# A change to a kernel

A Trainium2 kernel in raw Bass. Each change is traced through the code before it is run; then its result is given, and at the end why.

## The inputs

From the reference program:

~~~python
kernel_name = 'mk_decoder_postln_d2_seqx_r8_53abc7'
~~~

The reference program's inputs, by name, type and shape:

~~~text
x: float32 [32, 64, 256]
ctx_2048: float32 [32, 64, 256]
L0_attn_Wq: float32 [256, 256]
L0_attn_Wk: float32 [256, 256]
L0_attn_Wv: float32 [256, 256]
L0_attn_Wo: float32 [256, 256]
L0_attn_gamma: float32 [16]
L0_attn_beta: float32 [16]
L0_xattn_q_w: float32 [256, 256]
L0_xattn_q_b: float32 [256]
L0_xattn_k_w: float32 [256, 256]
L0_xattn_k_b: float32 [256]
L0_xattn_v_w: float32 [256, 256]
L0_xattn_v_b: float32 [256]
L0_xattn_k_img_w: float32 [256, 256]
L0_xattn_k_img_b: float32 [256]
L0_xattn_v_img_w: float32 [256, 256]
L0_xattn_v_img_b: float32 [256]
L0_xattn_o_w: float32 [256, 256]
L0_xattn_o_b: float32 [256]
L0_xattn_norm_q_w: float32 [256]
L0_xattn_norm_k_w: float32 [256]
L0_xattn_norm_k_img_w: float32 [256]
L0_ffn_Wg: float32 [16, 256]
L0_ffn_W1: float32 [16, 176, 256]
L0_ffn_W3: float32 [16, 176, 256]
L0_ffn_W2: float32 [16, 256, 176]
L0_ffn_Ws1: float32 [352, 256]
L0_ffn_Ws3: float32 [352, 256]
L0_ffn_Ws2: float32 [256, 352]
L1_attn_Wq: float32 [256, 256]
L1_attn_Wk: float32 [256, 64]
L1_attn_Wv: float32 [256, 64]
L1_attn_Wo: float32 [256, 256]
L1_xattn_Wq: float32 [256, 256]
L1_xattn_Wk: float32 [256, 256]
L1_xattn_Wv: float32 [256, 256]
L1_ffn_rw1: float32 [256, 128]
L1_ffn_rw2: float32 [128, 8]
L1_ffn_w1: float32 [8, 256, 1024]
L1_ffn_b1: float32 [8, 1024]
L1_ffn_w2: float32 [8, 1024, 256]
L1_ffn_b2: float32 [8, 256]
~~~

## The kernel

This version passes the check below. Parts that the changes do not touch are left out, as marked.

~~~python
import concourse.bass as bass
from concourse import mybir
from contextlib import ExitStack
import numpy as np
import itertools
F32 = mybir.dt.float32
BF16 = mybir.dt.bfloat16
U32 = mybir.dt.uint32
ACT = mybir.ActivationFunctionType
ALU = mybir.AluOpType
AX = mybir.AxisListType.X
BATCH, SEQ, DIM = 32, 64, 256
TOKENS = BATCH * SEQ
P = 128
# ... lines 15 to 17 left out
GTOK = TG * P
# ... lines 19 to 28 left out
NEG = -1.0e30
HS, SC = SHARED * I0, 3
class Steps:
    def __init__(self, sem, k=0):
        self.sem, self.k = sem, k
    def __call__(self, engine, instruction):
        self.k += 1
        instruction.then_inc(self.sem, 1)
        engine.wait_ge(self.sem, self.k)
    def link(self, engine, _, instruction):
        self(engine, instruction)
def heads(ap, h):
    return ap.rearrange("p (h d) -> p h d", h=h)
def product(nc, dst, stills, movings):
    n = len(stills)
    for i in range(n):
        last = nc.tensor.matmul(dst, stills[i], movings[i], start=i == 0, stop=i == n - 1)
    return last
def chunks(x, t):
    return [x[:, m, t * P:(t + 1) * P] for m in range(KC)]
class Count:
    def __init__(self, es, nc, name, per=1, step=1, counted=None):
        self.per, self.step = per, step
        self.sem, self.base = (counted.sem, counted.base + counted.total) if counted else (
            es.enter_context(nc.semaphore(name)), 0)
        self.total = PAIRS * per * step
    def at(self, i, k=0):
        return self.base + (i * self.per + k + 1) * self.step
class Banks:
    def __init__(self, es, nc, name, banks, uses):
        self.banks, self.uses = banks, uses
        self.place = {use: i for i, (use, _) in enumerate(uses)}
        assert len(self.place) == len(uses)
        self.full = es.enter_context(nc.semaphore(name + "full"))
        self.emptied = {e: es.enter_context(nc.semaphore(name + "emptied" + e)) for e in "AD"}
        self.next = 0
    def bank(self, use):
        return self.banks[self.place[use] % len(self.banks)]
    def done(self, i):
        engine = self.uses[i][1]
        return self.emptied[engine], sum(e == engine for _, e in self.uses[:i + 1])
    def before_fill(self, pe, use):
        i = self.place[use]
        assert i == self.next, (use, self.uses[self.next])
        self.next += 1
        if i >= len(self.banks):
            pe.wait_ge(*self.done(i - len(self.banks)))
    def wait_full(self, engine, use):
        engine.wait_ge(self.full, self.place[use] + 1)
    def wait_emptied(self, engine, use):
        engine.wait_ge(*self.done(self.place[use]))
def busy(nc, bank, block, n, blocks=4):
    dst = bank[:, 0:blocks * P].rearrange("p (c k) -> p c k", k=P)
    for _ in range(n):
        nc.tensor.matmul(dst, block, block.unsqueeze(1).broadcast_to([P, blocks, P]), start=True, stop=True)
PAIRS = TILES // 2
PTOK = 2 * P
RG = 4
def pair_tiles(p):
    return slice(2 * p, 2 * p + 2)
def row_scores(nc, S, still, moving, pair_in_group):
    for t in range(2):
        for m in range(KC):
            for r in range(RG):
                rows = slice(32 * r, 32 * r + 32)
                at = (2 * t + m) * P
                for s in range(PER):
                    seq = (2 * pair_in_group + t) * PER + s
                    last = nc.tensor.matmul(S[r][s * SEQ:(s + 1) * SEQ, at:at + P],
                                            still(rows, m, t, s), moving(rows, m, seq), start=True, stop=True)
    return last
def layer0(nc, es, io, fx):
    PJ, SB, OB = fx.PJ, fx.SB, fx.OB
    X, XTA = fx.X, fx.XT
    ROUNDS = PAIRS + 2
    def inputs_of(g):
        return {name: [(name, g, i) for i in range(n)] for name, n in
                (("la_q", 2), ("la_k", 2), ("la_var", 1), ("la_v", 2), ("xa_k", 2), ("xa_ks", 1), ("xa_kb", 1),
                 ("xa_v", 2))}
    fill = {(i, s): [] for i in range(-1, ROUNDS) for s in range(4)}
# ... lines 109 to 122 stand in the diff
            fill[i + 1, 2] += n["xa_ks"]
            fill[i + 1, 3] += n["xa_kb"] + n["xa_v"]
    kv_tiles = iter(("kv", t, 0) for t in range(TILES))
    among = {0: ("la_v", 0, 0)}
    for g in range(1, GROUPS):
        front, among[g] = next(kv_tiles), next(kv_tiles)
        fill[2 * (g - 1), 2] = [front] + fill[2 * (g - 1), 2] + [among[g]]
    KV_EARLY = 2 * (GROUPS - 1)
    for i, counts in ((PAIRS - 2, (2, 1, 1, 1)), (PAIRS - 1, (2, 1, 1, 1)), (PAIRS, (0, 0, 0, 0))):
        for s, n in enumerate(counts):
            fill[i, s] += [next(kv_tiles) for _ in range(n)]
    raw_chunks = iter(range(2 * SC))
    for i, counts in ((PAIRS, (2, 1, 1, 1)), (PAIRS + 1, (1, 0, 0, 0))):
        for s, n in enumerate(counts):
            fill[i, s] += [("up", c % SC, c // SC) for c in itertools.islice(raw_chunks, n)]
    def context_at(p):
        return 16 * (p // 2 + 1 + (p % 2 == 0))
    emptier = {"kv": "A", "up": "A", "la_q": "A", "la_k": "A", "la_var": "D", "la_v": "D", "xa_k": "A", "xa_ks": "D", "xa_kb": "A",
               "xa_v": "D", "la_otr": "A", "la_out": "D", "xa_xtr": "A", "xa_q": "A", "xa_qs": "D", "xa_otr": "A",
               "xa_out": "D", "r_xtr": "A", "r_logit": "D"}
    def la(i):
        return i < PAIRS
    def xa(i):
        return 0 <= i - 1 < PAIRS
    def router(i):
        return 0 <= i - 2 < PAIRS
    uses = list(fill[-1, 0])
    for i in range(ROUNDS):
        uses += fill[i, 0]
        uses += [("r_xtr", i - 2)] * router(i)
        uses += fill[i, 1]
        uses += [("la_otr", i)] * la(i)
        uses += [("r_logit", i - 2)] * router(i)
        uses += [("la_out", i)] * la(i)
        uses += fill[i, 2]
        uses += fill[i, 3]
        uses += [("xa_xtr", i)] * la(i)
        uses += [("xa_otr", i - 1)] * xa(i)
        uses += [("xa_q", i)] * la(i)
        uses += [("xa_out", i - 1)] * xa(i)
        uses += [("xa_qs", i)] * la(i)
    pj = Banks(es, nc, "l0_pj_", PJ, [(u, emptier[u[0]]) for u in uses])
    def sem(name):
        return es.enter_context(nc.semaphore("l0_" + name))
    def count(name, per=1, step=1):
        return Count(es, nc, "l0_" + name, per, step)
    idle = sem("idle")
    fold, folded, zeroed, ld_w, ld_n = sem("fold"), sem("folded"), sem("zeroed"), sem("ld_w"), sem("ld_n")
    ld_x, ld_xt, ld_c = (count(n, step=16) for n in ("ld_x", "ld_xt", "ld_c"))
    ls_full, xs_full, pt_full = count("ls_full"), count("xs_full"), count("pt_full", RG)
    ls_used, xs_used, pt_used = count("ls_used", RG), count("xs_used", RG), count("pt_used", RG)
    lw_ready, xw_ready = count("lw_ready", RG), count("xw_ready", RG)
    lo_full, lo_done, xo_full, xo_done = (count(n, 2) for n in ("lo_full", "lo_done", "xo_full", "xo_done"))
    fx.first_counts = {"pt_full": pt_full, "pt_used": pt_used, "lo_full": lo_full, "lo_done": lo_done,
                       "xo_full": xo_full, "xo_done": xo_done}
    ln1_done, ln2_done = count("ln1_done", 2), count("ln2_done", 2)
    ln1_stats, ln2_stats, ln1_root, ln2_root = (count(n) for n in ("ln1_stats", "ln2_stats", "ln1_root", "ln2_root"))
    biased, q_root, k_root, kx_full = count("biased"), count("q_root"), count("k_root"), count("kx_full")
    WLOADS, NLOADS = 4 * 16, 13 * 16
    with ExitStack() as mem:
        def sb(name, shape):
            return mem.enter_context(nc.sbuf_tensor("l0_" + name, shape, F32))
        wqk, wv = sb("wqk", [P, KC, 2 * DIM]), sb("wv", [P, KC, DIM])
        wo, wg = sb("wo", [P, KC, DIM]), sb("wg", [P, KC, E0])
        xwq, xwk, xwv, xwo = (sb("xw" + n, [P, KC, DIM]) for n in "qkvo")
        centre, gcentre = sb("centre", [P, P]), sb("gcentre", [P, P])
        gb, cols = sb("gb", [P, 2]), sb("cols", [P, 4, KC])
        par, cbp, parn = sb("par", [P, 2]), sb("cbp", [P, 3]), sb("parn", [P, KC, 2])
        vb, ob = sb("vb", [P, P]), sb("ob", [P, DIM])
        XTIN, CT = fx.inputs[:, 0], fx.inputs[:, 1]
        QM, KL = sb("QM", [P, 2, KC, GSEQ, 2, SEQ]), sb("KL", [P, 2, KC, GTOK])
        KX, V, V2 = (sb("KX", [P, 2, KC, GSEQ, 2, SEQ]), sb("V", [P, 2, TG, H16, 2 * 17]),
                     sb("V2", [P, 2, TG, PER, 8, 2 * 17]))
        SQ, SQK = fx.raw[:, 0:2 * KC], sb("SQK", [P, KC, GTOK])
        KR, RKB = fx.raw[:, 2 * KC:], sb("RKB", [P, GTOK])
        dq, tk, rk2 = sb("dq", [P, 2, TG, H16]), sb("tk", [P, TG, H16]), sb("rk2", [P, TG, H16])
        ks = sb("ks", [P, TG])
        W, WX, WT = sb("W", [P, RG, 4 * P]), sb("WX", [P, RG, 4 * P]), sb("WT", [P, RG, 4, P])
        O, OT, O2, OT2 = sb("O", [P, 2, DIM]), sb("OT", [P, KC, PTOK]), sb("O2", [P, 2, DIM]), sb("OT2", [P, KC, PTOK])
        XT = sb("XT", [P, KC, PTOK])
# ... lines 203 to 207 left out
        def kv_staged(t):
            return (XTA[:, t % 2, TOKENS - GTOK:] if t < KV_EARLY else SQK[:, t % 2, :])
        wnat = SQ.rearrange("p (n m) o -> p n m o", n=2)[:, :, :, 0:DIM]
        vecs = KR.rearrange("p m (v d) -> p (m v) d", d=DIM)
        with nc.Block() as block:
            @block.sync
            def _(sp):
# ... lines 215 to 253 left out
                for name, g, n in [use for i in range(-1, ROUNDS) for s in range(4) for use in fill[i, s]]:
                    use = name, g, n
                    if name == "kv":
                        pj.wait_emptied(sp, use)
                        sp.dma_start(fx.kv[g * P:(g + 1) * P, :], kv_staged(g)).then_inc(fx.kv_kept[g % 2], 16)
                        if g % 2 and g // 2 + 2 < PAIRS:
                            context(g // 2 + 2)
                    elif use == ("la_v", g, 1) and g + 1 < GROUPS:
                        pj.wait_full(sp, use)
                        load_channels(g + 1)
                    elif use == ("xa_v", g, 1):
                        pj.wait_full(sp, use)
                        if g + 1 < GROUPS:
                            load_context(g + 1)
                            if g == 0:
                                sp.wait_ge(fx.ready, fx.READY)
                                zero(fx.xs, fx.slots_zeroed, fx.NS0)
                            elif g == 1:
                                zero(fx.ys, fx.slots_zeroed, fx.NS0)
                            else:
                                zero(fx.xs1, fx.slots_zeroed1, fx.NS1)
                                zero(fx.ys1, fx.slots_zeroed1, fx.NS1)
                        else:
                            shared_weights()
                for b in range(2):
                    sp.wait_ge(fx.kv_kept[b], 16 * TILES // 2)
            @block.gpsimd
            def _(pool):
                nc.gpsimd.memset(V[:], 0.0).then_inc(zeroed, 1)
                nc.gpsimd.memset(V2[:], 0.0).then_inc(zeroed, 1)
                pool.wait_ge(zeroed, 2)
                for b in range(2):
                    for a in range(2):
                        half = slice(a * SEQ, (a + 1) * SEQ)
                        last = nc.gpsimd.memset(V2[half, b, :, :, :, a * 17 + 16:a * 17 + 17].rearrange(
                            "p t s j o -> p (t s) j o"), 1.0)
                last.then_inc(zeroed, 1)
                own = fx.pool_steps
                def root(dst, src, eps, done):
                    own(pool, nc.gpsimd.tensor_scalar(dst, src, eps, None, ALU.add))
                    nc.gpsimd.tensor_tensor(dst, dst, fx.neghalf[:, 0:1].broadcast_to([P, 2]), ALU.pow).then_inc(done.sem, 1)
                def norm_root(p, n, stats, done):
                    pool.wait_ge(stats.sem, stats.at(p))
                    root(rs[:, n], mv[:, n, :, 1], EPS_LN, done)
                def keys(g):
                    pj.wait_emptied(pool, ("xa_kb", g, 0))
                    own(pool, nc.gpsimd.tensor_tensor(KR, KR, RKB[:].unsqueeze(1).broadcast_to([P, KC, GTOK]),
                                                      ALU.mult))
                    for m in range(KC):
                        for a in range(2):
                            last = nc.gpsimd.tensor_scalar(
                                KX[:, g % 2, m, :, a, :], KR[:, m, :].rearrange("p (s k) -> p s k", s=GSEQ),
                                parn[:, m, a:a + 1], 1.0, ALU.mult, ALU.mult)
                    last.then_inc(kx_full.sem, 1)
                pool.wait_ge(fx.ready, fx.READY)
                pool.wait_ge(ld_n, NLOADS)
                pool.wait_ge(folded, 5)
                for i in range(ROUNDS):
                    if i == PAIRS - 2:
                        pj.wait_full(pool, ("xa_v", GROUPS - 1, 1))
                        nc.gpsimd.memset(fx.S13[:, :, :, HS:], 0.0)
                        nc.gpsimd.memset(fx.S2[:, SC - 1, :], 0.0).then_inc(fx.padded, 1)
                    if la(i):
                        norm_root(i, 0, ln1_stats, ln1_root)
                    for s in range(4):
                        for name, g, _ in fill[i, s]:
                            if name == "xa_ks":
                                pj.wait_emptied(pool, (name, g, 0))
                                nc.gpsimd.tensor_tensor(ks[:], ks[:], fx.neghalf[:, 0:1].broadcast_to([P, TG]),
                                                        ALU.pow).then_inc(k_root.sem, 1)
                            elif name == "xa_kb":
                                keys(g)
                    if la(i):
                        pj.wait_full(pool, ("xa_xtr", i))
                        nc.gpsimd.tensor_tensor(X[:, pair_tiles(i), :], X[:, pair_tiles(i), :],
                                                ob[:].unsqueeze(1).broadcast_to([P, 2, DIM]),
                                                ALU.add).then_inc(biased.sem, 1)
                        pj.wait_emptied(pool, ("xa_qs", i))
                        nc.gpsimd.tensor_tensor(qs[:, i % 2], qs[:, i % 2], fx.neghalf[:, 0:1].broadcast_to([P, 2]),
                                                ALU.pow).then_inc(q_root.sem, 1)
                    if xa(i):
                        norm_root(i - 1, 1, ln2_stats, ln2_root)
# ... lines 336 to 341 stand in the diff
                    for use in fill[i, s]:
                        name, g, m = use
                        if (use in among.values()) != later:
                            continue
                        if name == "kv":
                            pj.wait_full(act, use)
                            if g >= 2:
                                act.wait_ge(fx.kv_kept[g % 2], 16 * (g // 2))
                            if g == KV_EARLY:
                                pj.wait_full(act, ("xa_ks", GROUPS - 1, 0))
                            nc.scalar.activation(kv_staged(g), pj.bank(use)[:], ACT.Copy).then_inc(pj.emptied["A"], 1)
                        elif name == "up":
                            pj.wait_full(act, use)
                            if (g, m) == (0, 0):
                                pj.wait_emptied(act, ("la_var", GROUPS - 1, 0))
                                act.wait_ge(kx_full.sem, kx_full.at(GROUPS - 1))
                            nc.scalar.activation(fx.raw[:, m * SC + g, :], pj.bank(use)[:], ACT.Copy).then_inc(
                                pj.emptied["A"], 1)
                        elif name == "la_q":
                            pj.wait_full(act, use)
                            nc.scalar.activation(SQ[:, m, :], pj.bank(use)[:], ACT.Square, bias=cbp[:, 2:3])
                            for a in range(2):
                                last = nc.scalar.activation(
                                    QM[:, g % 2, m, :, a, :], pj.bank(use)[:].rearrange("p (s q) -> p s q", s=GSEQ),
                                    ACT.Identity, bias=cbp[:, a:a + 1], scale=par[:, a:a + 1])
                            last.then_inc(pj.emptied["A"], 1)
                        elif name == "la_k":
                            pj.wait_full(act, use)
                            nc.scalar.activation(SQ[:, KC + m, :], pj.bank(use)[:], ACT.Square, bias=cbp[:, 2:3])
                            nc.scalar.activation(KL[:, g % 2, m, :], pj.bank(use)[:], ACT.Identity,
                                                 bias=cbp[:, 2:3]).then_inc(pj.emptied["A"], 1)
                        elif name == "xa_k":
                            pj.wait_full(act, use)
                            if g:
                                act.wait_ge(kx_full.sem, kx_full.at(g - 1))
                            nc.scalar.activation(SQK[:, m, :], pj.bank(use)[:], ACT.Square, bias=cols[:, 1, m:m + 1])
                            nc.scalar.activation(KR[:, m, :], pj.bank(use)[:], ACT.Identity,
                                                 bias=cols[:, 1, m:m + 1]).then_inc(pj.emptied["A"], 1)
                        elif name == "xa_kb":
                            pj.wait_full(act, use)
                            nc.scalar.activation(RKB[:], pj.bank(use)[:], ACT.Copy).then_inc(pj.emptied["A"], 1)
                def turned_pair(use, dst):
                    pj.wait_full(act, use)
                    nc.scalar.activation(dst.rearrange("p m (t q) -> p t m q", t=2),
                                         pj.bank(use)[:].rearrange("p (t m q) -> p t m q", t=2, m=KC),
                                         ACT.Copy).then_inc(pj.emptied["A"], 1)
                def exps(j, which):
                    act.wait_ge(q_root.sem, q_root.at(j))
                    for r in which:
                        act.wait_ge(xs_used.sem, xs_used.at(j, r))
                        for t in range(2):
                            part = WX[:, r, t * PTOK:(t + 1) * PTOK]
                            last = nc.scalar.activation(part, part, ACT.Exp, scale=qs[:, j % 2, t:t + 1])
                        last.then_inc(xw_ready.sem, 1)
                inputs(-1, 0)
                for i in range(ROUNDS):
                    j = i - 1
                    if la(i):
                        for r in range(RG):
                            act.wait_ge(ls_used.sem, ls_used.at(i, r))
                            nc.scalar.activation(W[:, r], W[:, r], ACT.Square).then_inc(lw_ready.sem, 1)
                    inputs(i, 0)
                    if router(i):
                        turned_pair(("r_xtr", i - 2), XTA[:, :, (i - 2) * PTOK:(i - 1) * PTOK])
                    if xa(i):
                        exps(j, (0, 1))
                    inputs(i, 1)
                    if la(i):
                        use = ("la_otr", i)
                        pj.wait_full(act, use)
                        nc.scalar.activation(OT[:].rearrange("p a (c q) -> p c a q", c=2 * PER),
                                             pj.bank(use)[:].rearrange("p (c a q) -> p c a q", c=2 * PER, a=2),
                                             ACT.Copy).then_inc(pj.emptied["A"], 1)
                    inputs(i, 2)
                    if xa(i):
                        exps(j, (2, 3))
                        for r in range(RG):
                            act.wait_ge(pt_full.sem, pt_full.at(j, r))
                            nc.scalar.activation(WT[:, r].rearrange("p c q -> p (c q)"), SB[r][:],
                                                 ACT.Copy).then_inc(pt_used.sem, 1)
# ... lines 422 to 427 left out
                    if la(i):
                        use = ("xa_q", i)
                        pj.wait_full(act, use)
                        for m in range(KC):
                            got = pj.bank(use)[:, m * PTOK:(m + 1) * PTOK]
                            nc.scalar.activation(SQQ[:, m, :], got, ACT.Square, bias=cols[:, 0, m:m + 1])
# ... lines 434 to 436 left out
            def _(dve):
                own = fx.dve_steps
                nc.vector.memset(O[:, 0, 0:P], 1.0).then_inc(idle, 1)
# ... lines 440 to 460 left out
                def inputs(i, s):
                    for use in fill[i, s]:
                        name, g, n = use
                        if name not in ("la_var", "la_v", "xa_ks", "xa_v"):
# ... lines 465 to 467 left out
                        if name == "la_var":
# ... lines 469 to 474 left out
                        elif name == "la_v":
# ... lines 476 to 516 left out
                    pj.wait_emptied(dve, use)
                    for t in range(2):
                        last = nc.vector.bn_stats(st[:, n, t, :], X[:, 2 * p + t, :])
                    own(dve, last)
                    for t in range(2):
                        last = nc.vector.bn_aggr(mv[:, n, t, :], st[:, n, t, :])
                    last.then_inc(stats.sem, 1)
                def apply(p, n, rooted, done):
                    dve.wait_ge(rooted.sem, rooted.at(p))
                    for t in range(2):
                        x = X[:, 2 * p + t, :]
                        nc.vector.tensor_scalar(x, x, mv[:, n, t, 0:1], rs[:, n, t:t + 1], ALU.subtract,
                                                ALU.mult).then_inc(done.sem, 1)
                def softmax(j, which):
                    for r in which:
                        if r == 0:
                            dve.wait_ge(xs_full.sem, xs_full.at(j))
                        src = SB[r][:].rearrange("p (c k) -> p c k", k=SEQ)
                        own(dve, nc.vector.tensor_reduce(mx[:, r], src, AX, ALU.max))
                        nc.vector.tensor_tensor(WX[:, r].rearrange("p (c k) -> p c k", k=SEQ), src,
                                                mx[:, r].unsqueeze(2).broadcast_to([P, 8, SEQ]),
                                                ALU.subtract).then_inc(xs_used.sem, 1)
                inputs(-1, 0)
                for i in range(ROUNDS):
                    j = i - 1
                    if la(i):
                        dve.wait_ge(ls_full.sem, ls_full.at(i))
                        for r in range(RG):
                            nc.vector.tensor_tensor(W[:, r].rearrange("p (c q) -> p c q", q=SEQ),
                                                    SB[r][:].rearrange("p (c q) -> p c q", q=SEQ),
                                                    fx.cmask[:].unsqueeze(1).broadcast_to([P, 8, SEQ]),
                                                    ALU.mult).then_inc(ls_used.sem, 1)
                    inputs(i, 0)
                    if xa(i):
                        softmax(j, (0, 1))
                    if la(i):
                        g = i // 2
                        outputs(i, lo_full, lo_done, lambda t: O[:, t, :].rearrange("p (s j d) -> p j s d", s=2, d=16),
                                lambda t: dq[:, g % 2, 2 * (i % 2) + t].rearrange("p (j s) -> p j s", s=2))
                    inputs(i, 1)
                    if xa(i):
                        softmax(j, (2, 3))
                    if router(i):
                        use = ("r_logit", i - 2)
                        pj.wait_full(dve, use)
                        nc.vector.tensor_copy(fx.LG[:, pair_tiles(i - 2), :], pj.bank(use)[:, 0:2 * E0].rearrange(
                            "p (t e) -> p t e", t=2)).then_inc(pj.emptied["D"], 1)
                    if la(i):
                        if i % 2 == 0:
                            dve.wait_ge(ld_x.sem, ld_x.at(i // 2))
                        moments(("la_out", i), i, 0, ln1_stats)
                    inputs(i, 2)
                    if la(i):
                        apply(i, 0, ln1_root, ln1_done)
                    inputs(i, 3)
                    if xa(i):
                        outputs(j, xo_full, xo_done, lambda t: O2[:, t, :].rearrange("p (j s d) -> p j s d", s=2, d=16),
                                None)
                        dve.wait_ge(biased.sem, biased.at(j))
                        moments(("xa_out", j), j, 1, ln2_stats)
                    if la(i):
                        use = ("xa_qs", i)
                        pj.wait_full(dve, use)
                        nc.vector.tensor_scalar(qs[:, i % 2], pj.bank(use)[:, 0:2], DIM * EPS_RMS, None,
                                                ALU.add).then_inc(pj.emptied["D"], 1)
                    if xa(i):
                        apply(j, 1, ln2_root, ln2_done)
            @block.tensor
            def _(pe):
                pe.wait_ge(idle, 1)
                busy(nc, PJ[0], O[:, 0, 0:P], 3)
                pe.wait_ge(fx.ready, fx.READY)
                pe.wait_ge(ld_w, WLOADS)
                nc.tensor.matmul(OB[0][:, 0:1], centre[:], gb[:, 1:2], start=True, stop=True)
                busy(nc, PJ[0], O[:, 0, 0:P], 2)
                pe.wait_ge(folded, 1)
                for n in range(2):
                    for i in range(KC):
                        for m in range(KC):
                            last = nc.tensor.matmul(SB[2 * n + i][:, m * P:(m + 1) * P],
# ... lines 597 to 603 stand in the diff
                        at = (2 * v + m) * SEQ
# ... lines 605 to 611 stand in the diff
                    for s in range(PER):
                        for m in range(KC):
                            for a in range(2):
                                at = t * H16 + 8 * m + s
                                tok = slice(t * P + s * SEQ, t * P + (s + 1) * SEQ)
                                nc.tensor.matmul(bank[a * SEQ:(a + 1) * SEQ, at:at + 7:2], SQ[:, m, tok],
                                                 fx.hm16[:, a:8:2], start=True, stop=True)
                    for m in range(KC):
                        at = 4 * H16 + t * H16 + 8 * m
                        last = nc.tensor.matmul(bank[:, at:at + 8], SQ[:, KC + m, t * P:(t + 1) * P],
                                                fx.hm16[:], start=True, stop=True)
                    return last
                def keys_and_values(use):
                    t = use[1]
                    pe.wait_ge(fx.ld_kc[t // 2 % 2], context_at(t // 2))
                    return product(nc, pj.bank(use)[:], chunks(KC_T[:, t // 2 % 2], t % 2), [kvw[:, m, :] for m in range(KC)])
                def values(use):
                    _, g, n = use
                    for t in range(2):
                        last = product(nc, pj.bank(use)[:, t * DIM:(t + 1) * DIM], chunks(XTIN, 2 * n + t),
                                       [wv[:, m, :] for m in range(KC)])
                    return last
                def variance_steps(g, step):
                    pj.wait_emptied(pe, ("la_k", g, 1))
                    pj.before_fill(pe, ("la_var", g, 0))
                    for t in range(TG):
                        step(t)
                        last = variances(g, t)
                        if t == 1:
                            pj.before_fill(pe, among[g])
                            (values if g == 0 else keys_and_values)(among[g])
                    last.then_inc(pj.full, 2)
                def inputs(i, s):
                    for use in fill[i, s]:
                        name, g, n = use
                        if use in among.values():
                            continue
                        if name == "la_var":
                            variance_steps(g, lambda t: None)
                            continue
                        pj.before_fill(pe, use)
                        bank = pj.bank(use)
                        if name == "kv":
                            last = keys_and_values(use)
                        elif name == "up":
                            if (g, n) == (0, 0):
                                pe.wait_ge(fx.ld_sh, 8 * 16)
                                pj.wait_emptied(pe, ("r_xtr", 1))
                            last = product(nc, bank[:], [fx.S13[:, m, n, g * P:(g + 1) * P] for m in range(KC)],
                                           [XTA[:, m, 0:GTOK] for m in range(KC)])
                        elif name in ("la_q", "la_k"):
                            if use == ("la_q", g, 0):
                                pe.wait_ge(ld_xt.sem, ld_xt.at(g))
                            at = (DIM if name == "la_k" else 0) + n * P
                            last = product(nc, bank[:], [wqk[:, m, at:at + P] for m in range(KC)],
                                           [XTIN[:, m, :] for m in range(KC)])
                        elif name == "la_v":
                            last = values(use)
                        elif name == "xa_k":
                            if n == 0:
                                pe.wait_ge(ld_c.sem, ld_c.at(g))
                            last = product(nc, bank[:], [xwk[:, m, n * P:(n + 1) * P] for m in range(KC)],
                                           [CT[:, m, :] for m in range(KC)])
                        elif name == "xa_ks":
                            pj.wait_emptied(pe, ("xa_k", g, 1))
                            for t in range(TG):
                                last = product(nc, bank[:, t:t + 1], chunks(SQK, t), [fx.ones[:, 0:1]] * KC)
                        elif name == "xa_kb":
                            pe.wait_ge(k_root.sem, k_root.at(g))
                            for t in range(TG):
                                last = nc.tensor.matmul(bank[:, t * P:(t + 1) * P], ks[:, t:t + 1].broadcast_to([P, P]),
                                                        fx.ident[:], start=True, stop=True)
                        else:
                            for t in range(2):
                                for s in range(PER):
                                    tok = slice((2 * n + t) * P + s * SEQ, (2 * n + t) * P + (s + 1) * SEQ)
                                    at = (2 * t + s) * P
                                    for m in range(KC):
                                        for a in range(2):
                                            last = nc.tensor.matmul(bank[a * SEQ:(a + 1) * SEQ, at:at + P],
# ... lines 692 to 707 left out
                for i in range(ROUNDS):
                    j = i - 1
                    g, gx = i // 2, j // 2
                    if la(i):
                        pj.wait_emptied(pe, ("la_k", g, 1))
# ... lines 713 to 730 left out
                    if la(i):
                        pe.wait_ge(lw_ready.sem, lw_ready.at(i, RG - 1))
                        pj.wait_emptied(pe, ("la_v", g, 1))
# ... lines 734 to 745 left out
                    if la(i):
                        pe.wait_ge(lo_done.sem, lo_done.at(i, 1))
                        turn_pair(("la_otr", i), O)
# ... lines 749 to 765 left out
                    beside = xa(i) and any(u[0] == "la_var" for u in fill[i, 2])
                    if beside:
                        front, (_, g_next, _), _ = fill[i, 2]
# ... lines 769 to 807 left out
                    if la(i):
# ... lines 809 to 811 left out
                        for t in range(2):
                            last = product(nc, pj.bank(use)[:, t:t + 1], chunks(SQQ, t), [fx.ones[:, 0:1]] * KC)
                        last.then_inc(pj.full, 1)
I32 = mybir.dt.int32
class Route:
# ... lines 817 to 833 left out
        self.need, self.key, self.exp, self.rank, self.after = (sb(n, [P, 1]) for n in
                                                                ("need", "key", "exp", "rank", "after"))
# ... lines 836 to 849 left out
    def on_pe(self, nc, pe, before, ones, rank_bank, total_bank):
# ... lines 851 to 854 left out
        nc.tensor.matmul(total_bank[:, 0:n], ones[:], flat, start=True, stop=True).then_inc(self.counted, 1)
# ... lines 856 to 935 left out
    def order_on_dve(self, nc, dve, slot_no, ident, tile_row, key_bank, table_bank, fill=None, fills=((), ())):
# ... lines 937 to 958 left out
        for i in fills[0]:
            fill(i)
# ... lines 961 to 967 left out
        for i in fills[1]:
            fill(i)
        dve.wait_ge(self.counted, 3)
        v.tensor_copy(self.table[:].rearrange("p i n -> p (i n)"), table_bank[:, 0:3 * n]).then_inc(self.placed, 1)
    def order_on_pe(self, nc, pe, ones, key_bank, table_bank, between=None):
        pe.wait_ge(self.steps.sem, self.key_step)
        nc.tensor.matmul(key_bank[:, 0:P], ones[:], self.diag[:], start=True, stop=True).then_inc(self.counted, 1)
# ... lines 975 to 977 left out
        nc.tensor.matmul(table_bank[:, 0:3 * self.slot_tiles], ones[:], self.vals[:].rearrange("p i n -> p (i n)"),
                         start=True, stop=True).then_inc(self.counted, 1)
    def ready_on_dve(self, nc, dve, ident, req_bank, ready_bank, ahead, fill=None, fills=((), ())):
# ... lines 981 to 994 left out
        for i in fills[0]:
            fill(i)
# ... lines 997 to 1001 left out
        for i in fills[1]:
            fill(i)
        dve.wait_ge(self.counted, 5)
        v.tensor_copy(self.ready[:], ready_bank[:, 0:TILES]).then_inc(self.placed, 1)
    def ready_on_pe(self, nc, pe, ones, ident, req_bank, ready_bank, between=None):
# ... lines 1007 to 1011 left out
        nc.tensor.matmul(ready_bank[:, 0:TILES], ones[0:TILES, :], self.diag[0:TILES, 0:TILES],
                         start=True, stop=True).then_inc(self.counted, 1)
PEEL = 7
def tile_pipeline(engine, step, n, visits=(), done=0):
# ... lines 1016 to 1034 left out
def add_rows(nc, pool, fx, t, own, fetch=None):
# ... lines 1036 to 1078 left out
def moe0(nc, es, io, fx):
# ... lines 1080 to 1083 left out
    with ExitStack() as mem:
# ... lines 1085 to 1098 left out
        BT, BH, BU, BY = fx.PJ, fx.SB[0:2], fx.SB[2:4], fx.OB
# ... lines 1100 to 1111 left out
        with nc.Block() as block:
# ... lines 1113 to 1311 left out
            def _(pe):
# ... lines 1313 to 1335 left out
                r.on_pe(nc, pe, fx.before, fx.ones, BH[0], BH[1])
                shared_up(2, (1, 2))
                r.order_on_pe(nc, pe, fx.ones, BU[0], BU[1], lambda: shared_down(1))
                shared_up(3, (0,))
                r.ready_on_pe(nc, pe, fx.ones, fx.ident, BU[0], BU[1], lambda: shared_up(3, (1,)))
# ... lines 1341 to 1379 left out
                busy(nc, BH[0], fx.ones[:], 4)
# ... lines 1381 to 1384 left out
                busy(nc, BH[0], fx.ones[:], 2)
# ... lines 1386 to 1390 left out
                busy(nc, BH[0], fx.ones[:], 5)
def layer1(nc, es, io, fx):
    PJ, SB, OB, X = fx.PJ, fx.SB, fx.OB, fx.X
    ROUNDS = range(-1, PAIRS + 2)
# ... lines 1395 to 1413 left out
    pj = Banks(es, nc, "l1_pj_", PJ, [(u, "D" if u[0] in ("sa_k", "sa_v", "sa_out", "xb_out", "xb_q", "r1_logit") else "A") for u in uses])
# ... lines 1415 to 1424 left out
        count(n, fx.first_counts[n].per, counted=fx.first_counts[n]) for n in (
            "pt_full", "pt_used", "lo_full", "lo_done", "xo_full", "xo_done"))
# ... lines 1427 to 1434 left out
    with ExitStack() as mem:
# ... lines 1436 to 1447 left out
        O2, O, OT = sb("O2", [P, 2, DIM]), fx.GA[:, 1, 0:2], fx.GA[:, 1, 2:4]
        OT2 = sb("OT2", [P, 2, 2, PER, SEQ])
        SQ, SQK = sb("SQ", [P, 2, DIM]), sb("SQK", [P, 2, DIM])
# ... lines 1451 to 1461 left out
        with nc.Block() as block:
# ... lines 1463 to 1526 left out
            def _(act):
# ... lines 1528 to 1542 left out
                for i in ROUNDS:
# ... lines 1544 to 1561 left out
                    if has(i):
                        act.wait_ge(fx.ld_kc[i % 2], kv_at(i))
                        nc.scalar.activation(SQK[:], KV[:, i % 2, 0], ACT.Square).then_inc(k_squared.sem, 1)
# ... lines 1565 to 1604 left out
                    if has(i):
# ... lines 1606 to 1618 left out
                        nc.scalar.activation(SQ[:], pj.bank(use)[:].rearrange("p (t d) -> p t d", t=2),
                                             ACT.Square).then_inc(q_squared.sem, 1)
            @block.vector
            def _(dve):
# ... lines 1623 to 1662 left out
                own_order = O.rearrange("p t (n s d) -> p t n s d", s=2, d=D16)
# ... lines 1664 to 1668 left out
                for i in ROUNDS:
# ... lines 1670 to 1689 left out
                    if has(i):
                        dve.wait_ge(k_squared.sem, k_squared.at(i))
                        head_sums(1, SQK, k_summed)
# ... lines 1693 to 1736 left out
                    if has(i):
                        dve.wait_ge(q_squared.sem, q_squared.at(i))
                        dve.wait_ge(k_summed.sem, k_summed.at(i))
                        head_sums(0, SQ, q_summed)
# ... lines 1741 to 1746 left out
            def _(pe):
# ... lines 1748 to 1776 left out
                for i in ROUNDS:
# ... lines 1778 to 1801 left out
                    if has(j):
                        if last_rounds:
                            busy(nc, SB[0], fx.ones[:], 4)
                        pj.wait_emptied(pe, ("xb_q", j))
                        turn_pair(("xb_qtr", j), QN)
                    if last_rounds:
                        busy(nc, SB[0], fx.ones[:], 1, 2)
# ... lines 1809 to 1819 left out
                    if last_rounds:
                        busy(nc, SB[0], fx.ones[:], 1, 2)
# ... lines 1822 to 1833 left out
                    if last_rounds:
                        busy(nc, SB[0], fx.ones[:], 1, 2 if has(j) else 4)
# ... lines 1836 to 1882 left out
                    if last_rounds:
                        busy(nc, OB[0], fx.ones[:], 1, 2)
# ... lines 1885 to 1890 left out
                    if has(i):
                        pe.wait_ge(lo_done.sem, lo_done.at(i, 1))
                        turn_pair(("sa_otr", i), O)
                    if last_rounds:
                        busy(nc, OB[0], fx.ones[:], 1, 2)
# ... lines 1896 to 1901 left out
                    if has(j):
                        if last_rounds:
                            busy(nc, OB[0], fx.ones[:], 1, 2)
# ... lines 1905 to 1922 left out
                busy(nc, OB[0], fx.ones[:], 1, 2)
# ... lines 1924 to 1930 left out
def moe1(nc, es, io, fx):
# ... lines 1932 to 1935 left out
    with ExitStack() as mem:
# ... lines 1937 to 1940 left out
        X = fx.X
# ... lines 1942 to 1950 left out
        GA = sb("GA", [P, TILES, TOP1, DIM])
        used, term = sb("used", [P, TOP1, E1]), sb("term", [P, TILES, E1])
        st, mv, rs = sb("st", [P, TILES, 6]), sb("mv", [P, TILES, 2]), sb("rs", [P, TILES])
        BT, BU, BH, BY = fx.PJ, fx.SB[0:2], fx.SB[2:4], fx.OB
# ... lines 1955 to 1971 left out
        with nc.Block() as block:
# ... lines 1973 to 2185 left out
            def _(pe):
                pe.sem_inc(t_full, 4)
                pe.sem_inc(h_gelu, 2)
                r.on_pe(nc, pe, fx.before, fx.ones, BH[0], BH[1])
                nc.tensor.matmul(BY[0][:, 0:TOP1 * TILES * E1], fx.ones[:], r.hot[:].rearrange("p k t e -> p (k t e)"),
                                 start=True, stop=True).then_inc(used_full, 1)
                r.order_on_pe(nc, pe, fx.ones, BT[0], BT[1])
                r.ready_on_pe(nc, pe, fx.ones, fx.ident, BU[0], BU[1])
# ... lines 2194 to 2252 left out
                busy(nc, BH[0], fx.ones[:], 5)
                rows(0, 0)
                rows(1, 1)
                busy(nc, BH[0], fx.ones[:], 2)
# ... lines 2257 to 2265 left out
def decoder(nc, io):
    es = ExitStack()
    with es:
        fx = Fixed()
# ... lines 2270 to 2272 left out
        fx.PJ, fx.SB, fx.OB = banks[0:2], banks[2:6], banks[6:8]
        fx.ident, fx.ones = sb("ident", [P, P]), sb("ones", [P, P])
        fx.cmask = sb("cmask", [P, SEQ])
        fx.cneg = sb("cneg", [P, SEQ])
        fx.hm16 = sb("hm16", [P, 8])
        fx.hm8 = sb("hm8", [P, 16])
        fx.neghalf, fx.epsln, fx.epsrms = sb("neghalf", [P, 1]), sb("epsln", [P, 1]), sb("epsrms", [P, 1])
        fx.NS0 = (TOKENS * TOP0 + E0 * (P - 1)) // P
        fx.NS1 = (TOKENS * TOP1 + E1 * (P - 1)) // P
        rows = fx.NS0 * P
        fx.xs, fx.ys = (nc.dram_tensor(n, (rows, DIM), F32).ap() for n in ("xs", "ys"))
        fx.xs1, fx.ys1 = (nc.dram_tensor(n, (rows, DIM), F32).ap() for n, rows in
                          (("xs1", fx.NS1 * P), ("ys1", fx.NS1 * P)))
        fx.kv = nc.dram_tensor("kv", (TOKENS, 2 * DIM), F32).ap()
        fx.kv_kept, fx.ld_kc = ([es.enter_context(nc.semaphore(f"{n}{b}")) for b in range(2)] for n in ("kv_kept", "ld_kc"))
        fx.tri = sb("tri", [P, NGRP, NGRP])
        fx.last_first = sb("last_first", [P, E0])
        fx.before = sb("before", [P, P])
        fx.thresholds = sb("thresholds", [P, TILES])
        fx.tile_row = sb("tile_row", list(io["tile_row"].shape))
        fx.slot_no = sb("slot_no", [P, 2])
        fx.dve_steps, fx.pool_steps = (Steps(es.enter_context(nc.semaphore(n))) for n in ("dve_steps", "pool_steps"))
        fx.slots_zeroed = es.enter_context(nc.semaphore("slots_zeroed"))
        fx.slots_zeroed1 = es.enter_context(nc.semaphore("slots_zeroed1"))
        fx.LG1 = sb("LG1", [P, TILES, E1])
        early = es.enter_context(ExitStack())
        fx.raw = early.enter_context(nc.sbuf_tensor("raw", [P, 2 * SC, GTOK], F32, side="right"))
        fx.zeros, fx.LG = (early.enter_context(nc.sbuf_tensor(n, shape, F32, side="right")) for n, shape in (
            ("zeros", [P, DIM]), ("LG", [P, TILES, E0])))
        fx.inputs, fx.S2 = (early.enter_context(nc.sbuf_tensor(n, shape, F32, side="right")) for n, shape in (
            ("inputs", [P, 2, KC, GTOK]), ("S2", [P, SC, DIM])))
        fx.S13 = fx.inputs[:].rearrange("p a m t -> p (a m t)")[:, 0:KC * 2 * SC * P].rearrange(
            "p (m i h) -> p m i h", m=KC, i=2)
        fx.HT = fx.inputs[:].rearrange("p a m t -> p (a m t)")[:, KC * 2 * SC * P:].rearrange(
            "p (b c t) -> p b c t", b=2, c=2)
        fx.padded, fx.ld_sh = (es.enter_context(nc.semaphore(n)) for n in ("padded", "ld_sh"))
        (fx.pos0, fx.wt0), (fx.pos1, fx.wt1) = (
            (es.enter_context(nc.sbuf_tensor(n + "pos", [P, TILES, k], U32)), sb(n + "wt", [P, TILES, k]))
            for n, k in (("r0_", TOP0), ("r1_", TOP1)))
        fx.ready = es.enter_context(nc.semaphore("constants"))
        fx.READY = 15 * 16
        with nc.Block() as block:
            @block.scalar
            def _(act):
                for dst, src in ((fx.ident, io["ident"]), (fx.ones, io["ones"]), (fx.cmask, io["cmask"]), (fx.cneg, io["cneg"]),
# ... lines 2318 to 2322 left out
        fx.X, fx.GA = sb("X", [P, TILES, DIM]), sb("GA", [P, 2, TOP0, DIM])
# ... lines 2324 to 2333 left out
def layouts(a):
# ... lines 2335 to 2349 left out
    ar["ident"], ar["ones"] = np.eye(P, dtype=f), np.ones((P, P), f)
# ... lines 2351 to 2394 left out
~~~

## The check

Each version is built for the chip and then run in the instruction-level simulator with its race detector on. The run must end, and the outputs must be finite and agree with the reference within bounds. A version can fail by a data race, a semaphore race, a deadlock, NaN or inf, wrong values, a read of memory that it has not written, or a refusal by the build. The simulator fills memory that was never written with NaN and refuses most reads of bytes that still belong to an earlier tile.

## Change 1, to the kernel above

~~~diff
--- before.py
+++ after.py
@@ -109,14 +109,14 @@
     for g in range(GROUPS):
         n, i = inputs_of(g), 2 * (g - 1)
         if g == 0:
-            fill[-1, 0] += n["la_q"] + n["la_k"] + n["la_var"] + n["la_v"]
-            fill[0, 0] += n["xa_k"]
+            fill[-1, 0] += n["la_q"] + n["la_k"] + n["xa_k"][:1]
+            fill[0, 0] += n["la_var"] + n["la_v"] + n["xa_k"][1:]
             fill[0, 1] += n["xa_ks"]
             fill[0, 2] += n["xa_kb"]
             fill[0, 3] += n["xa_v"]
         else:
-            fill[i, 0] += n["la_q"]
-            fill[i, 1] += n["la_k"]
+            fill[i, int(g == 1)] += n["la_q"]
+            fill[i, 1 + int(g == 1)] += n["la_k"]
             fill[i, 2] += n["la_var"]
             fill[i + 1, 0] += n["la_v"]
             fill[i + 1, 1] += n["xa_k"]
@@ -336,6 +336,7 @@
             @block.scalar
             def _(act):
                 act.wait_ge(fx.ready, fx.READY)
+                nc.scalar.activation(SQ[:, 0, 0:1], fx.ones[:, 0:1], ACT.Square)
                 act.wait_ge(folded, 5)
                 act.wait_ge(zeroed, 3)
                 def inputs(i, s, later=False):
@@ -597,7 +598,7 @@
                                                     wnat[:, n, m, i * P:(i + 1) * P], gcentre[:],
                                                     start=True, stop=True)
                 last.then_inc(fold, 1)
-                busy(nc, PJ[0], O[:, 0, 0:P], 1)
+                busy(nc, PJ[0], O[:, 0, 0:P], 4)
                 pe.wait_ge(ld_n, NLOADS)
                 for v in range(4):
                     for m in range(KC):
@@ -605,7 +606,7 @@
                         last = nc.tensor.transpose(OB[1][:, at:at + SEQ], vecs[0:SEQ, v, m * P:(m + 1) * P],
                                                    fx.ident[0:SEQ, 0:SEQ])
                 last.then_inc(fold, 1)
-                busy(nc, PJ[0], O[:, 0, 0:P], 1)
+                busy(nc, PJ[0], O[:, 0, 0:P], 2)
                 pe.wait_ge(folded, 5)
                 def variances(g, t):
                     bank = pj.bank(("la_var", g, 0))
~~~

### Trace

1. The hunks in the diff's order.
   - Fill table, g == 0: `la_var` and `la_v` of group 0 move from `fill[-1, 0]` to `fill[0, 0]`, and `xa_k` of group 0 splits, index 0 into `fill[-1, 0]` and index 1 into `fill[0, 0]`. This touches the order of the `pj` banks (PJ, two banks), SQ, KR, V and dq.
   - Fill table, g == 1: `la_q` moves from slot (0, 0) to (0, 1), and `la_k` from (0, 1) to (0, 2). Groups 2 and up keep their slots.
   - ACT: a new `nc.scalar.activation(SQ[:, 0, 0:1], fx.ones[:, 0:1], ACT.Square)` between the waits on `fx.ready` and `folded`. It writes one fp32 column of SQ.
   - PE: `busy(nc, PJ[0], O[:, 0, 0:P], 1)` becomes 4, after the first fold.
   - PE: the second such call goes from 1 to 2, after the transposes.

2. Fill table, order of the banks. `uses` is built from the same `fill`, so the places move with it. For the first trips: `fill[-1, 0]` = la_q0, la_q1, la_k0, la_k1, xa_k0, at places 0 to 4; `fill[0, 0]` = la_var, la_v0, la_v1, xa_k1, at places 5 to 8. Does PE call `before_fill` in that order, given that `among[0]` is `("la_v", 0, 0)`? `inputs` meets la_var and calls `variance_steps(0, ...)`, which takes place 5, then `pj.before_fill(pe, among[g])` at t == 1 takes place 6. The loop then skips la_v0 and takes la_v1 at 7 and xa_k1 at 8. The assertion `i == self.next` holds over this printed part.

   With two banks, place 5 waits for place 3 (la_k1, emptied by ACT), place 6 for place 4 (xa_k0, ACT), place 7 for place 5 (la_var, DVE), and place 8 for place 6 (la_v0, DVE). `last.then_inc(pj.full, 2)` is issued after both fills, so DVE receives la_var and la_v0 together and can empty both. No cycle appears in those four.

3. Fill table, round 0 for the engines. Could DVE be asked for la_var too late? DVE in round 0 first waits `ls_full.at(0)`, whose scores need QM and KL, both written by ACT from la_q and la_k in slot (-1, 0). It then runs `inputs(0, 0)`, and only afterwards `outputs(i, lo_full, ...)`, which reads dq. PE's wait `pj.wait_emptied(pe, ("la_v", g, 1))` comes at the second la block, after slot 0 in `uses`. The lines between are left out (713 to 730), but the order of `uses` puts `fill[0, 0]` ahead of `r_xtr` and `la_otr`. No hang follows from the printed lines.

4. Fill table, reuse of SQ and XTIN by group 1. Does ACT overwrite SQ for group 1 while PE still reads it in `variances(0, t)`? ACT does `pj.wait_full(act, ("la_q", 1, 0))`, and that fill is a PE matmul issued after the variances of slot (0, 0). The Trainium skill's TensorE page states that matmuls start and complete in program order, so the reads have ended by then.

   XTIN: SP waits for la_v(0, 1) full, in slot (0, 0), then calls `load_channels(1)`; PE waits `ld_xt.at(1)` before la_q(1, 0) in slot (0, 1). That order survives the move.

5. Fill table, split xa_k and group 1. xa_k(0, 0) has n == 0 and still carries the wait on `ld_c`; xa_k(0, 1) follows it on the same queue. `xa_ks` waits `("xa_k", 0, 1)` emptied, and sits in slot (0, 1), later. KR aliases `vecs`, but ACT's inputs come after `folded` reaches 5.

   `fill[0, 2]` becomes kv 0, xa_kb, la_k0, la_k1, la_var, kv 1. The three-way unpacking `front, (_, g_next, _), _ = fill[i, 2]` is guarded by `xa(i)`, false at i = 0. At i = 2 the list is kv, la_var, kv: three items, unchanged. The group-1 la_var waits `("la_k", 1, 1)` emptied, which ACT reaches in the same slot ahead of the later kv 1. A middle trip (i = 2) and the last group keep the old slots, so nothing new arises there.

6. New ACT instruction, its operands. `fx.ones[:, 0:1]` is a loaded constant behind `fx.ready`, Square is a plain function here, and the output is fp32 SBUF, which ScalarE may write. Who else owns the bytes written? `SQ = fx.raw[:, 0:2 * KC]`, and further down `wnat = SQ.rearrange("p (n m) o -> p n m o", n=2)[:, :, :, 0:DIM]`. With n = 0, m = 0, o = 0, `wnat[:, 0, 0, 0]` is exactly `SQ[:, 0, 0]`. The written column is the first column of a natural weight.

7. New ACT instruction, the other party. PE reads that column in the fold: `wnat[:, n, m, i * P:(i + 1) * P]` with n = m = i = 0 covers columns 0 to 127 of block (0, 0), all partitions. PE gets there after `fx.ready`, `ld_w` at WLOADS = 64 and `folded` at 1. Whatever fills `wnat` must also write those bytes earlier; its line is left out, but the PE read is printed.

   Is the ACT write ordered before the PE read? The activation carries no `then_inc`, and no later ACT increment sits before the fold: ACT's next lines wait `folded` 5 and `zeroed` 3. So PE waits on nothing that follows it. Is it ordered after the PE read? ACT has waited only for `fx.ready`, which counts the 15 constant loads (15 * 16 = 240). The wait that did place ACT's SQ writes after the fold, `act.wait_ge(folded, 5)`, stands one line below the new instruction. Neither direction is ordered: ACT can write 1.0 into the column before, during or after the fold reads it, and equally around the load that fills it. The Trainium skill's overview says that engines run in parallel and synchronise only through semaphores, so unsynchronised access to the same memory is a real hazard. This suspicion is followed to a failure.

8. PE `busy` calls. They write PJ[0] from `O[:, 0, 0:P]`, which DVE set to 1.0 under `idle`. More repetitions of the same matmul on the same queue add no reader or writer. PJ[0] is later overwritten by la_q0 with start set, on the same in-order engine. O is already read by these calls before the `folded` 5 wait, so the extra copies sit in the same interval between waits. These close.

9. Weighing. The bank order, the group moves and the busy calls hold by the printed waits. The new activation conflicts with PE's read of `wnat[:, 0, 0, 0]` and with the load of it, on every schedule without an ordering edge. Were the write to land after the load and before the fold, the weight column would become 1.0 and values would be wrong; but the unordered pair exists whatever the timing, and a race detector meets it first. The forecast is a data race on SQ/`wnat`.

Verdict before the run: it fails with a data race (chance of passing: 4 in 100).

### Result

The version failed with a data race.

~~~text
RaceCondition: Single-core race (core 0)
WRITE(raw) without proper synchronization with prior op WRITE(raw) that updates l0_ld_w to 16, but this WRITE only waited on l0_ld_w >= 0. The prior op is SDMA packets on HWDGE queue of SP (qSPDynamicHW) engines 0,1,2,3,4,5,6,7,8,9,10,11,12,13,14,15 (#0 on engine 0).
Prior Instruction I-82 :  SP DMACopy out=[dt.float32@raw_set:[[3072, 128], [512, 2], [1, 256]]] in=[dt.float32@in_la_wq_set:[[256, 128], [32768, 2], [1, 256]]] queue=qSPDynamicHW mode=Copy oob_is_err=True cce_op=AluOpType.bypass single_packet=False ant_dge_precooked=True  update:S[l0_ld_w]+=16
Current Instruction I-325 : ACT Activation wait:S[constants]>=240 out=[dt.float32@raw_set:[[3072, 128], [1, 1]]] in=[dt.float32@ones_set:[[128, 128], [1, 1]], 0, 1, 0] func=ActivationFunctionType.Square 
~~~

## Trying a fix

Steps 6 and 7 already found it: ACT's new Square, I-325, waits only on `constants` >= 240 and writes `SQ[:, 0, 0:1]`, part of `raw`, while SP's load I-82 fills that buffer and adds 16 to `l0_ld_w`. It needs a destination outside the staging area; `RKB` is otherwise written only by ACT.

~~~diff
--- before.py
+++ after.py
@@ -337,5 +337,5 @@
             def _(act):
                 act.wait_ge(fx.ready, fx.READY)
-                nc.scalar.activation(SQ[:, 0, 0:1], fx.ones[:, 0:1], ACT.Square)
+                nc.scalar.activation(RKB[:, 0:1], fx.ones[:, 0:1], ACT.Square)
                 act.wait_ge(folded, 5)
                 act.wait_ge(zeroed, 3)
~~~

`RKB` is a separate tensor, so the early write meets neither the load nor the fold. ACT rewrites it at `xa_kb` after waiting for a PE fill that depends on earlier ACT increments, and Pool reads it after that bank is emptied. No space or count changes. Left-out early uses of `RKB`, or a fault in the moved group 0 and group 1 fills that the race hid, remain the risk; the printed waits make both unlikely. Chance of passing: 85 in 100.

The patched version passed the check.

The run confirms that moving the early Square off `raw` clears the report; the patched version was not run on a chip. The patch cures the fault: the conflicting write is gone, no wait is added, and the instruction keeps its early place, so nothing of the change is given up. That ACT is the sole writer of `RKB` holds for the printed lines; lines 203 to 207 and other left-out ones were not seen. The moved fills and the longer `busy` calls passed only together.

## Why change 1 failed

The rule that decides the case comes from the Trainium skill's overview: engines run in parallel and synchronise only through semaphores. The message names the ACT write and SP's load of the same bytes: the new Square waits only on `constants` >= 240, which says nothing of `l0_ld_w`. Before the change, `act.wait_ge(folded, 5)` stood ahead of ACT's writes to SQ and kept them behind the fold, and so behind the load, since PE waits for `ld_w` at `WLOADS` before the fold. The lines that raise `folded` are left out, so that last order is inferred.

A chip can be harmed: if the ACT write lands after the load and before PE's fold reads `wnat`, 128 elements of one weight column (those of block m = 0) become 1.0. Not run.

The trace in hindsight. The forecast was right. Steps 6 and 7 decided it, and both hold: the `wnat` alias of SQ, and the new instruction placed ahead of `act.wait_ge(folded, 5)`.

Recounted: places 5 to 8 and the places they wait on, 4 * 16 = 64 for `WLOADS`, 15 * 16 = 240, and the six items of `fill[0, 2]`.

Step 7 put the PE read first and the load second; the message names the load. The line of that load is left out, and the step said so. Step 3 also leaned on left-out lines.

The patched version keeps the new fill order and the extra `busy` calls, so its run agrees with what steps 2 to 5 and 8 closed.

To carry over. When an instruction is added or moved ahead of a wait, resolve its operands through every view of the buffer, and check that each conflicting load, read or write of those bytes elsewhere is ordered before it or after it.
